# A change to a kernel

A Trainium2 kernel in raw Bass. Each change is traced through the code before it is run; then its result is given, and at the end why.

## The inputs

The reference program's inputs, by name, type and shape:

~~~text
x: float32 [64, 64, 128]
ctx_1024: float32 [64, 64, 128]
mask_BxS2_fk1: float32 [64, 64]
mask_BxS2_ik0: int32 [64, 64]
L0_xattn_Wq: float32 [128, 1024]
L0_xattn_Wk: float32 [128, 1024]
L0_xattn_Wv: float32 [128, 1024]
L0_xattn_Wo: float32 [1024, 128]
L0_ffn_rW1: float32 [128, 512]
L0_ffn_rb1: float32 [512]
L0_ffn_rW2: float32 [512, 512]
L0_ffn_rb2: float32 [512]
L0_ffn_rW3: float32 [512, 8]
L0_ffn_rb3: float32 [8]
L0_ffn_eW1: float32 [8, 128, 512]
L0_ffn_eb1: float32 [8, 512]
L0_ffn_eW2: float32 [8, 512, 128]
L0_ffn_eb2: float32 [8, 128]
L1_xattn_q_w: float32 [128, 128]
L1_xattn_q_b: float32 [128]
L1_xattn_k_w: float32 [128, 128]
L1_xattn_k_b: float32 [128]
L1_xattn_v_w: float32 [128, 128]
L1_xattn_v_b: float32 [128]
L1_ffn_kernel: bfloat16 [128, 128]
L1_ffn_input_scale: float32 [1]
L1_ffn_kernel_scale: float32 [1]
L1_ffn_bias: bfloat16 [128]
L2_xattn_Wq: float32 [128, 128]
L2_xattn_bq: float32 [128]
L2_xattn_Wk: float32 [128, 128]
L2_xattn_bk: float32 [128]
L2_xattn_Wv: float32 [128, 128]
L2_xattn_bv: float32 [128]
L2_xattn_Wo: float32 [128, 128]
L2_xattn_bo: float32 [128]
L2_ffn_router_w: float32 [8, 128]
L2_ffn_w1: float32 [8, 512, 128]
L2_ffn_b1: float32 [8, 512]
L2_ffn_w2: float32 [8, 128, 512]
L2_ffn_b2: float32 [8, 128]
L3_xattn_q_w: float32 [128, 128]
L3_xattn_q_b: float32 [128]
L3_xattn_k_w: float32 [128, 128]
L3_xattn_k_b: float32 [128]
L3_xattn_v_w: float32 [128, 128]
L3_xattn_v_b: float32 [128]
L3_xattn_o_w: float32 [128, 128]
L3_xattn_o_b: float32 [128]
L3_ffn_router_w: float32 [8, 128]
L3_ffn_experts_bias: float32 [8]
L3_ffn_w1: float32 [8, 128, 256]
L3_ffn_w3: float32 [8, 128, 256]
L3_ffn_w2: float32 [8, 256, 128]
L3_ffn_sw1: float32 [1, 128, 256]
L3_ffn_sw3: float32 [1, 128, 256]
L3_ffn_sw2: float32 [1, 256, 128]
~~~

## The kernel

This version passes the check below. Parts that the changes do not touch are left out, as marked.

~~~python
import itertools
from contextlib import ExitStack
import numpy as np
import concourse.bass as bass
from concourse import mybir
F32 = mybir.dt.float32
F32R = mybir.dt.float32r
BF16 = mybir.dt.bfloat16
U32 = mybir.dt.uint32
I32 = mybir.dt.int32
ALU = mybir.AluOpType
ACT = mybir.ActivationFunctionType
# ... lines 13 to 22 left out
UNITS = TILES // UNIT
UTOK = UNIT * P
# ... lines 25 to 220 left out
def wide_attention(core, later):
# ... lines 222 to 227 left out
    with ExitStack() as stack:
# ... lines 229 to 252 left out
        xhat_ready, xt_made, high_taken, low_taken = sem("xhat_ready"), sem("xt_made"), sem("high_taken"), sem("low_taken")
# ... lines 254 to 274 left out
        with nc.Block() as block:
# ... lines 276 to 454 left out
            def _(act):
# ... lines 456 to 458 left out
                for s in range(TILES + LAG):
# ... lines 460 to 506 left out
                    if starts_group(s):
                        act.wait_ge(xt_made, g + 1)
# ... lines 509 to 525 left out
            def _(pe):
# ... lines 527 to 557 left out
                for s in range(TILES + LAG):
# ... lines 559 to 620 left out
                    if starts_group(s):
# ... lines 622 to 629 left out
                        ins.then_inc(xt_made, 1)
# ... lines 631 to 661 left out
def narrow_attention(core, name, over_keys, masked_keys, later=(), early=True):
# ... lines 663 to 670 left out
    with ExitStack() as stack:
# ... lines 672 to 707 left out
        xhat_ready, xt_made, xt_taken = sem("xhat_ready"), sem("xt_made"), sem("xt_taken")
# ... lines 709 to 726 left out
        with nc.Block() as block:
# ... lines 728 to 941 left out
            def _(act):
                arrived(core, act, name)
                act.wait_ge(norm_ready, 1)
                def normalise(s):
                    if s.past(2):
                        act.wait_ge(xt_made, s.at(1, -1))
# ... lines 948 to 957 left out
                def body(s):
# ... lines 959 to 964 left out
                    if p.inside(DUOS):
                        act.wait_ge(xt_made, p.at(1, 1))
# ... lines 967 to 1027 left out
            def _(pe):
# ... lines 1029 to 1077 left out
                def x_back(u):
# ... lines 1079 to 1085 left out
                    ins.then_inc(xt_made, 1)
# ... lines 1087 to 1221 left out
def prepare_product(core, dve, parts, done):
    nc, w = core.nc, core.w
    value, power, rounded = (part[:] for part in parts)
    made = [0]
    def link(ins):
        made[0] += 1
        ins.then_inc(done, 1)
    def settled():
        dve.wait_ge(done, made[0])
    nc.vector.tensor_copy(core.ident_bf[:], w["ident"][:])
    nc.vector.tensor_tensor(core.fp8_product[:], w["fp8_scales"][:, 0:1], w["fp8_scales"][:, 1:2], ALU.mult)
    link(nc.vector.reciprocal(core.fp8_inverses[:], w["fp8_scales"][:]))
    yield
    settled()
    link(nc.vector.tensor_scalar(value, w["fp8_kernel"][:], core.fp8_inverses[:, 1:2], None, ALU.mult))
    yield
    settled()
    link(nc.vector.tensor_scalar(power.bitcast(U32), value.bitcast(U32), 0x7F800000, None, ALU.bitwise_and))
    yield
    settled()
    link(nc.vector.tensor_scalar(power, power, 2.0 ** -6, 1.5 * 2.0 ** 20, ALU.max, ALU.mult))
    yield
    settled()
    link(nc.vector.tensor_tensor(rounded, value, power, ALU.add))
    yield
    settled()
    link(nc.vector.tensor_tensor(rounded, rounded, power, ALU.subtract))
    yield
    settled()
    link(nc.vector.tensor_scalar(power, rounded, 2.0 ** 64 / 470 * 2.0 ** 64, 0.0, ALU.mult, ALU.mult))
    yield
    settled()
    link(nc.vector.tensor_tensor(core.fp8_kernel_q[:], rounded, power, ALU.add))
    yield
    settled()
PREPARE_LINKS = 9
def fp8_product(core):
    nc, w = core.nc, core.w
    with ExitStack() as stack:
        sb = lambda n, shape, dt=F32: core.sb("fp8_" + n, shape, dt, stack)
        pair = lambda n, shape, dt=F32: [sb(f"{n}{k}", shape, dt) for k in range(2)]
        sem = lambda n: core.stage_sem("fp8_" + n)
        x_bf = pair("x_bf", [P, UNIT, P], BF16)
        value, rounded, guard = pair("value", [P, UTOK]), pair("rounded", [P, UTOK]), pair("guard", [P, UTOK])
        power = sb("power", [P, UTOK])
        x_q, x_qt = pair("x_q", [P, UTOK], BF16), pair("x_qt", [P, UTOK], BF16)
        kernel_q, ident_bf, inverses, product = core.fp8_kernel_q, core.ident_bf, core.fp8_inverses, core.fp8_product
        shift = sb("shift", [P, TILES])
        y_bf, y_biased = pair("y_bf", [P, UTOK], BF16), pair("y_biased", [P, UTOK], BF16)
        shifted = sem("shifted")
        normed, valued, rounding, guarded, quantized = (sem(n) for n in ("normed", "valued", "rounding", "guarded", "quantized"))
        xt_made, xt_taken, made_y, y_cast = sem("xt_made"), sem("xt_taken"), sem("made_y"), sem("y_cast")
        y_summed, added, stats_made = sem("y_summed"), sem("added"), sem("stats_made")
        t_bank, y_bank = core.bank[0:2], core.bank[2:4]
        t_bf = [t_bank[k][:].bitcast(BF16)[:, 0:UTOK] for k in range(2)]
        x_of = lambda u: core.x[:, u * UNIT:(u + 1) * UNIT].rearrange("p a c -> p (a c)")
        ROUND = 4
        with nc.Block() as block:
            @block.vector
            def _(dve):
                def shifts(tiles):
                    nc.vector.scalar_tensor_tensor(shift[:, tiles], core.mean[:, tiles], -1.0, core.rstd[:, tiles],
                                                   ALU.mult, ALU.mult).then_inc(shifted, 1)
                shifts(FIRST_HALF)
                to_end = norm_links(core, dve, SECOND_HALF)
                for_next = norm_links(core, dve, FIRST_HALF)
                def between(u):
                    if u < 2:
                        some_links(to_end, 2)
                    if u == UNITS - 1:
                        some_links(for_next, 2)
                def round_unit(u):
                    v, r = value[u % 2][:], rounded[u % 2][:]
                    dve.wait_ge(valued, u + 1)
                    nc.vector.tensor_scalar(power[:].bitcast(U32), v.bitcast(U32), 0x7F800000, None, ALU.bitwise_and).then_inc(rounding, 1)
                    between(u)
                    dve.wait_ge(rounding, ROUND * u + 1)
                    nc.vector.tensor_scalar(power[:], power[:], 2.0 ** -6, 1.5 * 2.0 ** 20, ALU.max, ALU.mult).then_inc(rounding, 1)
                    between(u)
                    dve.wait_ge(rounding, ROUND * u + 2)
                    if u >= 2:
                        dve.wait_ge(quantized, u - 1)
                    nc.vector.tensor_tensor(r, v, power[:], ALU.add).then_inc(rounding, 1)
                    between(u)
                    dve.wait_ge(rounding, ROUND * u + 3)
# ... lines 1307 to 1318 stand in the diff
                        ins = nc.vector.bn_stats(core.stats[:, t], core.x[:, t])
                    ins.then_inc(stats_made, 1)
                for s in range(UNITS + 3):
                    if s == UNITS - 1:
                        dve.wait_ge(stats_made, UNITS // 2)
                    if s < UNITS:
                        round_unit(s)
                    if s == 1:
                        some_links(to_end, NORM_LINKS)
                        shifts(SECOND_HALF)
                    if s == UNITS:
# ... lines 1330 to 1343 stand in the diff
                    nc.gpsimd.tensor_tensor(y_biased[u % 2][:].rearrange("p (t c) -> p t c", t=UNIT),
                                            y_bf[u % 2][:].rearrange("p (t c) -> p t c", t=UNIT),
# ... lines 1346 to 1351 stand in the diff
                def normalise_unit(u):
                    if u == UNITS // 2:
                        act.wait_ge(shifted, 2)
                    if u >= 2:
                        act.wait_ge(valued, u - 1)
                    for t in range(UNIT):
                        at = u * UNIT + t
                        ins = nc.scalar.activation(x_bf[u % 2][:, t], core.x[:, at], ACT.Identity, bias=shift[:, at:at + 1],
                                                   scale=core.rstd[:, at:at + 1])
                    ins.then_inc(normed, 1)
                    act.wait_ge(normed, u + 1)
                    if u >= 2:
                        act.wait_ge(rounding, ROUND * (u - 1))
                    nc.scalar.activation(value[u % 2][:], x_bf[u % 2][:].rearrange("p t c -> p (t c)"), ACT.Copy,
                                         scale=inverses[:, 0:1]).then_inc(valued, 1)
                def guard_unit(u):
                    act.wait_ge(rounding, ROUND * (u + 1))
                    if u >= 2:
                        act.wait_ge(quantized, u - 1)
                    nc.scalar.activation(guard[u % 2][:], rounded[u % 2][:], ACT.Copy, scale=2.0 ** 64 / 470 * 2.0 ** 64
                                         ).then_inc(guarded, 1)
                def take_turned(u):
                    act.wait_ge(xt_made, u + 1)
                    if u >= 2:
                        act.wait_ge(made_y, u - 1)
                    nc.scalar.copy(x_qt[u % 2][:], t_bf[u % 2]).then_inc(xt_taken, 1)
                def cast_unit(u):
                    act.wait_ge(made_y, u + 1)
                    if u >= 2:
                        act.wait_ge(y_summed, u - 1)
                    nc.scalar.activation(y_bf[u % 2][:], y_bank[u % 2][:], ACT.Copy, scale=product[:, 0:1]).then_inc(y_cast, 1)
                normalise_unit(0)
                normalise_unit(1)
                for s in range(UNITS + 2):
                    if s < UNITS:
                        guard_unit(s)
                    if 0 <= s - 1 < UNITS:
                        take_turned(s - 1)
                    if s + 2 < UNITS:
                        normalise_unit(s + 2)
                    if 0 <= s - 1 < UNITS:
                        cast_unit(s - 1)
            @block.tensor
            def _(pe):
                for u in range(UNITS):
                    pe.wait_ge(quantized, u + 1)
                    if u >= 2:
                        pe.wait_ge(xt_taken, u - 1)
                    for t in range(UNIT):
                        ins = nc.tensor.transpose(t_bf[u % 2][:, t * P:t * P + P], x_q[u % 2][:, t * P:t * P + P], ident_bf[:])
                    ins.then_inc(xt_made, 1)
                    pe.wait_ge(xt_taken, u + 1)
                    if u >= 2:
                        pe.wait_ge(y_cast, u - 1)
                    for t in range(UNIT):
                        ins = nc.tensor.matmul(y_bank[u % 2][:, t * P:t * P + P], x_qt[u % 2][:, t * P:t * P + P], kernel_q[:],
                                               start=True, stop=True)
                    ins.then_inc(made_y, 1)
                arrived(core, pe, "route")
                keep_warm(core, core.bank[4], 12)
def unit_stats(core, dve, added, u):
    dve.wait_ge(added, u.at(1, 1))
    dve.wait_ge(added, 1)
    for t in range(UNIT):
        core.nc.vector.bn_stats(tile_of(core.stats, u, UNIT, t), tile_of(core.x, u, UNIT, t))
BLOCKS = 2 * TILES + EXPERTS
FILLED = (2 * TOKENS + EXPERTS * (P - 1)) // P
SLOT_ROWS = BLOCKS * P
PAD_TOKEN = -SLOT_ROWS % TOKENS
GATHERS = 8
OUTS = 8
STAGED = 8
TO_HIDDEN, TO_OUTPUT = 2, 5
DEEP = 4
ACT_TILES = 5
def sparse_experts(core, name, out=None):
    nc, w = core.nc, core.w
    gated = name == "moe3"
    nf = 2 if gated else 4
    hid_cols = nf * P
    cols = w[name + "_pack"].shape[2]
    w2_at = 2 * hid_cols if gated else hid_cols
    b1_at, b2_at = 1024, 1028
    first_e = 1 if gated else 0
    rows = nc.dram_tensor(name + "_rows", (TOKENS, D), F32).ap()
    by_token = lambda ap: ap.rearrange("(p t) c -> p t c", p=P)
    choices = 2 * TILES
    with ExitStack() as stack:
        sb = lambda n, shape, dt=F32: core.sb(f"{name}_{n}", shape, dt, stack)
        sem = lambda n: core.stage_sem(f"{name}_{n}")
        shift = sb("shift", [P, TILES])
        xhat = [sb(f"xhat{n}", [P, UNIT, P]) for n in range(4)]
        logits_t = [sb(f"logits_t{n}", [P, P]) for n in range(2)]
        x_t = sb("x_t", [P, UNITS if gated else 2, UTOK])
        logits = sb("logits", [P, TILES, EXPERTS])
        match = sb("match", [P, TILES, EXPERTS])
        best = sb("best", [P, 2, TILES])
        first = sb("first", [P, TILES])
        one_hot = sb("one_hot", [P, 2, TILES, EXPERTS])
        chosen = sb("chosen", [P, TILES * EXPERTS], BF16)
        per_tile = sb("per_tile", [P, 2])
        before = sb("before", [P, 2, (TILES + 1) * EXPERTS], BF16)
        counts_u = sb("counts_u", [P, EXPERTS], U32)
        blocks_of = sb("blocks_of", [P, EXPERTS])
        sums = sb("sums", [P, EXPERTS, EXPERTS])
        ends, starts = sb("ends", [P, EXPERTS]), sb("starts", [P, EXPERTS])
        ranks = sb("ranks", [P, TILES, EXPERTS])
        placed = sb("placed", [P, 2, TILES, EXPERTS])
        pos = sb("pos", [P, choices])
        pos_u = core.slot2[:].rearrange("p k t -> p (k t)")
        split_u = sb("split_u", [P, 2, choices], U32)
        split = sb("split", [P, 2, choices])
        hot = sb("hot", [P, choices * (P // 2 + BLOCKS)])
        row_hot = hot[:, 0:choices * P // 2].bitcast(BF16).rearrange("p (g r) -> p g r", g=choices)
        block_hot = hot[:, choices * P // 2:].bitcast(BF16).rearrange("p (g k b) -> p g k b", g=choices, k=2)
        in_block = sb("in_block", [P, choices, BLOCKS], BF16)
        table = sb("table", [P, 2, BLOCKS])
        dest_f, padding = sb("dest_f", [P, BLOCKS]), sb("padding", [P, BLOCKS])
        source = sb("source", [P, BLOCKS], U32)
        passed = sb("passed", [1, BLOCKS, EXPERTS])
        expert_f = sb("expert_f", [1, BLOCKS])
        expert_of = sb("expert_of", [1, BLOCKS], I32)
        apart, lean = sb("apart", [P, TILES]), sb("lean", [P, TILES])
        weight = core.weight2
        at_hidden, at_xb = 4 * cols, 4 * cols + 2 * nf * P
# ... lines 1477 to 1486 left out
        xt_made, xt_taken = sem("xt_made"), sem("xt_taken")
# ... lines 1488 to 1508 left out
        with nc.Block() as block:
# ... lines 1510 to 1532 left out
            def _(dve):
                arrived(core, dve, name, "route")
                to_end = norm_links(core, dve, SECOND_HALF)
                for u in range(UNITS):
                    if u == UNITS // 2:
                        some_links(to_end, NORM_LINKS)
                    if u >= 4:
                        dve.wait_ge(rows_stored[u % 4], DMA_INC)
                        dve.wait_ge(xt_made, u - 3)
# ... lines 1542 to 1654 left out
            def _(act):
# ... lines 1656 to 1661 left out
                for u in range(UNITS):
                    act.wait_ge(xt_made, u + 1)
# ... lines 1664 to 1705 left out
            def _(pe):
# ... lines 1707 to 1719 left out
                for u in range(UNITS + 2):
                    if u < UNITS:
# ... lines 1722 to 1726 left out
                        ins.then_inc(xt_made, 1)
# ... lines 1728 to 1832 left out
def attention_into_experts(core, d, out):
# ... lines 1834 to 1847 left out
    with ExitStack() as stack:
# ... lines 1849 to 1872 left out
        xhat_ready, xt_made, xt_taken = sem("xhat_ready"), sem("xt_made"), sem("xt_taken")
# ... lines 1874 to 1925 left out
        with nc.Block() as block:
# ... lines 1927 to 1954 left out
            def _(pool):
# ... lines 1956 to 1976 left out
                for duo in range(3, BACK_AHEAD):
                    if duo in (4, 6):
                        pool.wait_ge(xt_made, duo // 2 - 1)
# ... lines 1980 to 2334 left out
            def _(act):
# ... lines 2336 to 2358 left out
                for s in range(STEPS_ALL):
# ... lines 2360 to 2363 left out
                    if inside(p):
                        act.wait_ge(xt_made, p + 1)
# ... lines 2366 to 2387 left out
                    if inside(s):
                        act.wait_ge(norm_ready, part_of(s) + 1)
                        if s >= 2:
                            act.wait_ge(xt_made, s - 1)
# ... lines 2392 to 2451 left out
            def _(pe):
# ... lines 2453 to 2473 left out
                def x_back(u):
# ... lines 2475 to 2481 left out
                    ins.then_inc(xt_made, 1)
# ... lines 2483 to 2693 left out
    def add(self, name, key, count, first=0):
# ... lines 2695 to 3250 left out
~~~

## The check

Each version is built for the chip and then run in the instruction-level simulator with its race detector on. The run must end, and the outputs must be finite and agree with the reference within bounds. A version can fail by a data race, a semaphore race, a deadlock, NaN or inf, wrong values, a read of memory that it has not written, or a refusal by the build. The simulator fills memory that was never written with NaN and refuses most reads of bytes that still belong to an earlier tile.

## Change 1, to the kernel above

~~~diff
--- before.py
+++ after.py
@@ -1307,12 +1307,6 @@
                     nc.vector.tensor_tensor(r, r, power[:], ALU.subtract).then_inc(rounding, 1)
                     between(u)
                     dve.wait_ge(rounding, ROUND * u + 4)
-                def quantize_unit(u):
-                    dve.wait_ge(guarded, u + 1)
-                    if u >= 2:
-                        dve.wait_ge(xt_made, u - 1)
-                    nc.vector.scalar_tensor_tensor(x_q[u % 2][:], guard[u % 2][:], 0.0, rounded[u % 2][:], ALU.mult, ALU.add
-                                                   ).then_inc(quantized, 1)
                 def stats(u):
                     dve.wait_ge(added, u + 1)
                     for t in range(u * UNIT, (u + 1) * UNIT):
@@ -1330,14 +1324,18 @@
                         some_links(for_next, 4)
                     if 0 <= s - 3 < UNITS - 1:
                         stats(s - 3)
-                    if 0 <= s - 1 < UNITS:
-                        quantize_unit(s - 1)
                     if s == UNITS:
                         some_links(for_next, NORM_LINKS)
             @block.gpsimd
             def _(pool):
                 arrived(core, pool, "fp8")
-                for u in range(UNITS):
+                def quantize_unit(u):
+                    pool.wait_ge(guarded, u + 1)
+                    if u >= 2:
+                        pool.wait_ge(xt_made, u - 1)
+                    nc.gpsimd.scalar_tensor_tensor(x_q[u % 2][:], guard[u % 2][:], 0.0, rounded[u % 2][:], ALU.mult, ALU.add
+                                                   ).then_inc(quantized, 1)
+                def add_unit(u):
                     pool.wait_ge(y_cast, u + 1)
                     if u >= 2:
                         pool.wait_ge(added, u - 1)
@@ -1346,6 +1344,11 @@
                                             w["fp8_bias"][:].unsqueeze(1).to_broadcast([P, UNIT, P]), ALU.add).then_inc(y_summed, 1)
                     pool.wait_ge(y_summed, u + 1)
                     nc.gpsimd.tensor_tensor(x_of(u), x_of(u), y_biased[u % 2][:], ALU.add).then_inc(added, 1)
+                for s in range(UNITS + 1):
+                    if s < UNITS:
+                        quantize_unit(s)
+                    if s >= 1:
+                        add_unit(s - 1)
             @block.scalar
             def _(act):
                 act.wait_ge(shifted, 1)
~~~

### Trace

1. Hunks in order.
- Hunk 1 deletes `quantize_unit` from the vector block: its waits on `guarded` and `xt_made`, its write of `x_q`, its increment of `quantized`.
- Hunk 2 deletes the call at `s - 1` on the vector queue and defines `quantize_unit` on gpsimd, reading `guard[u % 2]` and `rounded[u % 2]`, writing `x_q[u % 2]`. The old unit body becomes `add_unit`.
- Hunk 3 adds a Pool loop of `UNITS + 1` trips: `quantize_unit(s)`, then `add_unit(s - 1)`.

2. Operand legality. The new instruction is `nc.gpsimd.scalar_tensor_tensor(x_q..., guard..., 0.0, rounded..., ALU.mult, ALU.add)`. All three tensors come from `sb` through `core.sb`: fp32 `[P, UTOK]` inputs and a BF16 output of the same shape. None is in PSUM, so the rule in the Trainium skill's PSUM page that GpSimd cannot touch PSUM is met. The PSUM buffers `t_bf` and `y_bank` remain with PE and ACT. Whether Pool takes this two-operator opcode the Trainium skill does not say; the printed Pool code shows only `tensor_tensor`. This remains an open risk for the build, not a finding.

3. Does Pool read `guard` and `rounded` after they are written? For u=0, DVE's fourth rounding instruction brings `rounding` to 4; ACT's `act.wait_ge(rounding, ROUND * (u + 1))` waits for 4, writes `guard[0]` and raises `guarded` to 1. Pool waits for `guarded` 1. The wait covers `guard` directly and `rounded` through ACT's wait on DVE's completion. For u=5 the numbers are `rounding` 24 and `guarded` 6, slot 1. Each byte has a writer before the first read.

4. Can DVE overwrite `rounded` while Pool still reads it? Formerly the reader was on the same queue. DVE has `if u >= 2: dve.wait_ge(quantized, u - 1)` before the add into `r`. At u=2 that is `quantized` 1, incremented by Pool's unit 0 on completion; at u=3 it is 2, from unit 1. Since Pool alone increments `quantized`, and units run in order, value u-1 means unit u-2, the last reader of that slot, has finished. The slot reuse is ordered. The in-place subtract follows the same wait and a wait on the add.

5. Can ACT overwrite `guard`? `guard_unit(2)` waits `quantized` 1, again Pool's unit 0 completion. The wait names the right reader on its new engine.

6. Is `x_q` safe at both ends? PE waits `quantized` u+1 before the transposes. Pool's unit 2 waits `xt_made` 1, raised by the last transpose of unit 0; the Trainium skill's tensor page says MATMULs complete in program order, so the last transpose's increment covers all of that unit's. The write-after-write on slot 0 is covered by the same chain: quantized, PE, xt_made. Pool's own consecutive instructions could otherwise overlap between cores, as the GPSIMD page warns.

7. Pool neighbours. `quantize_unit(s)` now sits between the x add of unit s-2 and the bias add of unit s-1. It touches `x_q`, `guard`, `rounded`; its neighbours touch `y_biased`, `y_bf`, `w["fp8_bias"]`, `core.x`. No bytes are shared. `y_biased` keeps `pool.wait_ge(added, u - 1)` and `y_summed` u+1.

8. Does the new Pool order deadlock? Pool issues q0, q1, a0, q2, a1, and so on.
- q0 needs `guarded` 1: ACT guard(0) needs `rounding` 4, from DVE round 0, fed by normalise(0).
- q1 needs `guarded` 2: ACT at s=1, after normalise(2) in s=0, which needs `valued` 1 and `rounding` 4. DVE round 1 reaches 8 with no wait on `quantized`.
- a0 needs `y_cast` 1: ACT's cast(0) at s=1, after take_turned(0), which needs `xt_made` 1 from q0, and normalise(3), which needs `rounding` 8. PE's unit 0 product needs only `xt_taken` 1.
- q2 needs `guarded` 3: guard(2) at s=2 needs `rounding` 12; DVE round 2 needs `quantized` 1. All available.

9. A middle trip: q5 follows a3. a3 needs `y_cast` 4, from ACT's s=4, after guard(4) and take_turned(3). guard(4) needs `quantized` 3 and `rounding` 20; DVE round 4 needs `quantized` 3 too. q3 and q4 precede a3 on Pool, and q4 needs only guard(4). cast(3) waits `y_summed` 2, from a1. Each request points to something earlier. The cycle is absent.

10. Does DVE's `stats` create a loop? At s=3, `stats(0)` waits `added` 1. a0 needs q1 and cast(0), both independent of DVE's later steps. At s=5, `stats(2)` waits `added` 3: a2 comes after q3, and q3 needs round 3, already issued; cast(2) is at ACT s=3, behind guard(3) and normalise(5), which needs `valued` 4 and `rounding` 16, both earlier. In general `stats(s - 3)` needs a(s-3), which needs q(s-2), rounded two steps before.

11. The end: at Pool s=UNITS only `add_unit(UNITS - 1)` runs, after q of the last unit in the preceding trip. Its `y_cast` UNITS comes at ACT's s=UNITS. Totals remain UNITS for `quantized` and `added`, so no waiter falls short.

12. Which orders did the removed DVE waits supply incidentally? `to_end` and `for_next` write norm results. ACT reads first-half `core.rstd` in normalise. At s=UNITS-1 `between` runs after `dve.wait_ge(valued, u + 1)` with u=UNITS-1, so every normalise is done. The stats that `for_next` reads are covered by `stats_made` UNITS // 2, unchanged. `power` reuse is held by the `rounding` waits at each unit's end. The bodies of `norm_links` are left out, but DVE's remaining waits still cover these neighbours.

13. Semaphores and values. `quantized` has one incrementing engine, Pool; `guarded` has one, ACT; `rounding` only DVE. No wait can be met by a foreign increment. The arithmetic is the same `guard * 0 + rounded`, with the same BF16 output. `arrived(core, pool, "fp8")` now precedes quantization, which only delays it for a load; its body is left out.

14. Weighing. The riskiest new access is Pool's read of `rounded` against DVE's overwrite, closed by `dve.wait_ge(quantized, u - 1)`. Dependencies and loop order hold. The remaining doubt is acceptance of `scalar_tensor_tensor` on Pool by the build. The forecast is a pass, with a build refusal the leading alternative.

Verdict before the run: it passes the check (chance of passing: 74 in 100).

### Result

The version was refused by the build.

~~~text
ValueError: I-12084: Engine Pool is invalid for TensorScalarPtr instruction. Must be DVE. A scalar_tensor_tensor runs only on the Vector engine (DVE), and the compiler refuses the program. Use nc.vector.scalar_tensor_tensor
  line 3146, in program: fp8_product(core)
  line 1329, in fp8_product: @block.gpsimd
  line 1349, in _: quantize_unit(s)
  line 1336, in quantize_unit: nc.gpsimd.scalar_tensor_tensor(x_q[u % 2][:], guard[u % 2][:], 0.0, rounded[u % 2][:], ALU.mult, ALU.add
~~~

## Trying a fix

The message refuses Pool for the TensorScalarPtr instruction that `nc.gpsimd.scalar_tensor_tensor` produces, and says that this operation runs only on DVE. Its failing line, 1336, is the statement that change 1 moved from the vector block; step 2 left its acceptance open. A repair that keeps quantization on Pool has to compute `guard * 0.0 + rounded` there in a form that Pool accepts, and keep the NaN for an infinite guard. The printed Pool code already builds `tensor_tensor`. `guard - guard` is zero for a finite value and NaN for infinity, so a subtract in place followed by an add serves. The add needs a wait on the subtract. Two increments of `quantized` per unit supply it without another semaphore, so the three other waits on it must double. No other printed Pool instruction has the slip.

~~~diff
--- before.py
+++ after.py
@@ -1301,5 +1301,5 @@
                     dve.wait_ge(rounding, ROUND * u + 2)
                     if u >= 2:
-                        dve.wait_ge(quantized, u - 1)
+                        dve.wait_ge(quantized, 2 * (u - 1))
                     nc.vector.tensor_tensor(r, v, power[:], ALU.add).then_inc(rounding, 1)
                     between(u)
@@ -1334,6 +1334,7 @@
                     if u >= 2:
                         pool.wait_ge(xt_made, u - 1)
-                    nc.gpsimd.scalar_tensor_tensor(x_q[u % 2][:], guard[u % 2][:], 0.0, rounded[u % 2][:], ALU.mult, ALU.add
-                                                   ).then_inc(quantized, 1)
+                    nc.gpsimd.tensor_tensor(guard[u % 2][:], guard[u % 2][:], guard[u % 2][:], ALU.subtract).then_inc(quantized, 1)
+                    pool.wait_ge(quantized, 2 * u + 1)
+                    nc.gpsimd.tensor_tensor(x_q[u % 2][:], guard[u % 2][:], rounded[u % 2][:], ALU.add).then_inc(quantized, 1)
                 def add_unit(u):
                     pool.wait_ge(y_cast, u + 1)
@@ -1371,5 +1372,5 @@
                     act.wait_ge(rounding, ROUND * (u + 1))
                     if u >= 2:
-                        act.wait_ge(quantized, u - 1)
+                        act.wait_ge(quantized, 2 * (u - 1))
                     nc.scalar.activation(guard[u % 2][:], rounded[u % 2][:], ACT.Copy, scale=2.0 ** 64 / 470 * 2.0 ** 64
                                          ).then_inc(guarded, 1)
@@ -1398,5 +1399,5 @@
             def _(pe):
                 for u in range(UNITS):
-                    pe.wait_ge(quantized, u + 1)
+                    pe.wait_ge(quantized, 2 * (u + 1))
                     if u >= 2:
                         pe.wait_ge(xt_taken, u - 1)
~~~

Pool now issues only `tensor_tensor` for quantization, and the add waits for the subtract. Unit u ends at `quantized` 2u+2, the count that PE awaits; DVE and ACT await 2(u-1), the end of unit u-2, before reusing `rounded` and `guard`. No wait points later than before, so the order stays free of a cycle. The remaining risks are the build's acceptance of subtract on Pool and a race hidden by the refusal; both look smaller than the case for a pass. Chance of passing: 86 in 100.

The patched version passed the check.

The run confirms that the build accepts both `tensor_tensor` forms on Pool and that the doubled counts hold in the simulator; the patched version was not run on a chip. The patch cures the fault and keeps quantization on Pool, at the price of a second instruction and a wait per unit. The subtract also stands behind `pool.wait_ge(xt_made, u - 1)`, which only the write of `x_q` needs.

## Why change 1 failed

The deciding rule, that a `scalar_tensor_tensor` runs only on the Vector engine, comes from the build's message. Before the change the statement was protected by being issued from `nc.vector`. No semaphore value, slot or loop order plays a part in the refusal: the same Pool order of `quantize_unit(s)` before `add_unit(s - 1)` passes once the operations are ones that Pool takes, with the old waits kept, those on `quantized` doubled in count, and one wait added between the two Pool instructions.

On a chip. The build refuses this version, so no program exists and nothing reaches a chip.

The trace in hindsight. Step 2 asked the right question and then left it as "an open risk for the build, not a finding". Step 14 ranked the refusal only second.

The printed code gave a pointer: the Pool block of `fp8_product` issues only `nc.gpsimd.tensor_tensor`, while both printed `scalar_tensor_tensor` calls, in `shifts` and in `quantize_unit`, are `nc.vector`. Step 2 noted the first half and gave it little weight. That pattern is a warning, not a proof; the rule itself stands in the message.

The counts in steps 3 to 11 recount correctly, for example `rounding` 20 and `quantized` 3 for `guard_unit(4)`. Step 9 is wrong in saying that q4 needs only guard(4): `quantize_unit(4)` also waits for `xt_made` 3, raised by PE's unit 2. That unit's transposes need q2 and earlier work only, so the step's conclusion stands. The refused version itself never ran. The patched version keeps its Pool order, with `quantized` counted twice per unit, so that 3 becomes 6, and it passed without a race or a deadlock.

To carry over. When a change moves an instruction to another engine, check first whether that engine accepts that very operation, apart from operand memory, dtype and waits. Here `scalar_tensor_tensor` is accepted on the Vector engine only, and an operation that the printed code issues on one engine alone deserves that check before any semaphore is traced.
